# Pool engine: the remainder subtraction split into a core routine and a slot wrapper, plus a new prologue order for the first four groups and the second tile's gathers

A Trainium2 kernel in raw Bass, reviewed for correctness before it was run.

## The reference

~~~python
import numpy as np
import jax
import jax.numpy as jnp
def _softmax(x, axis=-1):
    return jax.nn.softmax(x, axis=axis)
def _gelu(x):
    return jax.nn.gelu(x, approximate=True)
def _silu(x):
    return jax.nn.silu(x)
def _sigmoid(x):
    return jax.nn.sigmoid(x)
def _layernorm(x, axis=-1, eps=1e-05):
    m = jnp.mean(x, axis=axis, keepdims=True)
    v = jnp.var(x, axis=axis, keepdims=True)
    return (x - m) / jnp.sqrt(v + eps)
def _scatter_add(tgt, idx, src, axis=0):
    return tgt.at[idx].add(src)
def _segment_sum(src, seg, n):
    return jax.ops.segment_sum(src, seg, n)
kernel_name = 'mk_dlrm_tower_d1_rec_r8_035604'
def setup_inputs(seed: int=0):
    np.random.seed(seed)
    _w = jnp.asarray
    def _rec_inputs():
        import jax
        import jax.numpy as jnp
        _tk = jax.random.key(seed)
        dense_ctx = jax.random.normal(jax.random.fold_in(_tk, 190), (2048, 16), jnp.float32)
        ids = jnp.stack([jax.random.randint(jax.random.fold_in(_tk, 200 + f), (2048,), 0, v, jnp.int32) for f, v in enumerate([1250, 1250, 1250, 1250, 1250, 1000, 1250, 1000, 125000, 1250, 1250, 1250, 125000, 1250, 125000, 1250, 1000, 12500, 125000, 12500, 125000, 12500, 125000, 1000, 1000, 12500, 1000, 1250, 125000, 125000, 125000, 1250, 1000, 1250, 12500, 1250, 125000, 1000, 1250])], axis=1)
        tbl_0 = 0.05 * jax.random.normal(jax.random.fold_in(_tk, 500 + 0), (1250, 16), jnp.float32)
        tbl_1 = 0.05 * jax.random.normal(jax.random.fold_in(_tk, 500 + 1), (1250, 16), jnp.float32)
        tbl_2 = 0.05 * jax.random.normal(jax.random.fold_in(_tk, 500 + 2), (1250, 16), jnp.float32)
        tbl_3 = 0.05 * jax.random.normal(jax.random.fold_in(_tk, 500 + 3), (1250, 16), jnp.float32)
        tbl_4 = 0.05 * jax.random.normal(jax.random.fold_in(_tk, 500 + 4), (1250, 16), jnp.float32)
        tbl_5 = 0.05 * jax.random.normal(jax.random.fold_in(_tk, 500 + 5), (1000, 16), jnp.float32)
        tbl_6 = 0.05 * jax.random.normal(jax.random.fold_in(_tk, 500 + 6), (1250, 16), jnp.float32)
        tbl_7 = 0.05 * jax.random.normal(jax.random.fold_in(_tk, 500 + 7), (1000, 16), jnp.float32)
        tbl_8 = 0.05 * jax.random.normal(jax.random.fold_in(_tk, 500 + 8), (125000, 16), jnp.float32)
        tbl_9 = 0.05 * jax.random.normal(jax.random.fold_in(_tk, 500 + 9), (1250, 16), jnp.float32)
        tbl_10 = 0.05 * jax.random.normal(jax.random.fold_in(_tk, 500 + 10), (1250, 16), jnp.float32)
        tbl_11 = 0.05 * jax.random.normal(jax.random.fold_in(_tk, 500 + 11), (1250, 16), jnp.float32)
        tbl_12 = 0.05 * jax.random.normal(jax.random.fold_in(_tk, 500 + 12), (125000, 16), jnp.float32)
        tbl_13 = 0.05 * jax.random.normal(jax.random.fold_in(_tk, 500 + 13), (1250, 16), jnp.float32)
        tbl_14 = 0.05 * jax.random.normal(jax.random.fold_in(_tk, 500 + 14), (125000, 16), jnp.float32)
        tbl_15 = 0.05 * jax.random.normal(jax.random.fold_in(_tk, 500 + 15), (1250, 16), jnp.float32)
        tbl_16 = 0.05 * jax.random.normal(jax.random.fold_in(_tk, 500 + 16), (1000, 16), jnp.float32)
        tbl_17 = 0.05 * jax.random.normal(jax.random.fold_in(_tk, 500 + 17), (12500, 16), jnp.float32)
        tbl_18 = 0.05 * jax.random.normal(jax.random.fold_in(_tk, 500 + 18), (125000, 16), jnp.float32)
        tbl_19 = 0.05 * jax.random.normal(jax.random.fold_in(_tk, 500 + 19), (12500, 16), jnp.float32)
        tbl_20 = 0.05 * jax.random.normal(jax.random.fold_in(_tk, 500 + 20), (125000, 16), jnp.float32)
        tbl_21 = 0.05 * jax.random.normal(jax.random.fold_in(_tk, 500 + 21), (12500, 16), jnp.float32)
        tbl_22 = 0.05 * jax.random.normal(jax.random.fold_in(_tk, 500 + 22), (125000, 16), jnp.float32)
        tbl_23 = 0.05 * jax.random.normal(jax.random.fold_in(_tk, 500 + 23), (1000, 16), jnp.float32)
        tbl_24 = 0.05 * jax.random.normal(jax.random.fold_in(_tk, 500 + 24), (1000, 16), jnp.float32)
        tbl_25 = 0.05 * jax.random.normal(jax.random.fold_in(_tk, 500 + 25), (12500, 16), jnp.float32)
        tbl_26 = 0.05 * jax.random.normal(jax.random.fold_in(_tk, 500 + 26), (1000, 16), jnp.float32)
        tbl_27 = 0.05 * jax.random.normal(jax.random.fold_in(_tk, 500 + 27), (1250, 16), jnp.float32)
        tbl_28 = 0.05 * jax.random.normal(jax.random.fold_in(_tk, 500 + 28), (125000, 16), jnp.float32)
        tbl_29 = 0.05 * jax.random.normal(jax.random.fold_in(_tk, 500 + 29), (125000, 16), jnp.float32)
        tbl_30 = 0.05 * jax.random.normal(jax.random.fold_in(_tk, 500 + 30), (125000, 16), jnp.float32)
        tbl_31 = 0.05 * jax.random.normal(jax.random.fold_in(_tk, 500 + 31), (1250, 16), jnp.float32)
        tbl_32 = 0.05 * jax.random.normal(jax.random.fold_in(_tk, 500 + 32), (1000, 16), jnp.float32)
        tbl_33 = 0.05 * jax.random.normal(jax.random.fold_in(_tk, 500 + 33), (1250, 16), jnp.float32)
        tbl_34 = 0.05 * jax.random.normal(jax.random.fold_in(_tk, 500 + 34), (12500, 16), jnp.float32)
        tbl_35 = 0.05 * jax.random.normal(jax.random.fold_in(_tk, 500 + 35), (1250, 16), jnp.float32)
        tbl_36 = 0.05 * jax.random.normal(jax.random.fold_in(_tk, 500 + 36), (125000, 16), jnp.float32)
        tbl_37 = 0.05 * jax.random.normal(jax.random.fold_in(_tk, 500 + 37), (1000, 16), jnp.float32)
        tbl_38 = 0.05 * jax.random.normal(jax.random.fold_in(_tk, 500 + 38), (1250, 16), jnp.float32)
        _rk = jax.random.fold_in(_tk, 7)
        W_top1 = 0.0693375 * jax.random.normal(jax.random.fold_in(_tk, 801), (208, 512), jnp.float32)
        W_top2 = 0.0441942 * jax.random.normal(jax.random.fold_in(_tk, 802), (512, 256), jnp.float32)
        W_top3 = 0.0625 * jax.random.normal(jax.random.fold_in(_tk, 803), (256, 1), jnp.float32)
        b_top1 = jnp.zeros((512,), jnp.float32)
        b_top2 = jnp.zeros((256,), jnp.float32)
        return (dense_ctx, ids, tbl_0, tbl_1, tbl_2, tbl_3, tbl_4, tbl_5, tbl_6, tbl_7, tbl_8, tbl_9, tbl_10, tbl_11, tbl_12, tbl_13, tbl_14, tbl_15, tbl_16, tbl_17, tbl_18, tbl_19, tbl_20, tbl_21, tbl_22, tbl_23, tbl_24, tbl_25, tbl_26, tbl_27, tbl_28, tbl_29, tbl_30, tbl_31, tbl_32, tbl_33, tbl_34, tbl_35, tbl_36, tbl_37, tbl_38, W_top1, b_top1, W_top2, b_top2, W_top3)
    dense_ctx, ids, tbl_0, tbl_1, tbl_2, tbl_3, tbl_4, tbl_5, tbl_6, tbl_7, tbl_8, tbl_9, tbl_10, tbl_11, tbl_12, tbl_13, tbl_14, tbl_15, tbl_16, tbl_17, tbl_18, tbl_19, tbl_20, tbl_21, tbl_22, tbl_23, tbl_24, tbl_25, tbl_26, tbl_27, tbl_28, tbl_29, tbl_30, tbl_31, tbl_32, tbl_33, tbl_34, tbl_35, tbl_36, tbl_37, tbl_38, W_top1, b_top1, W_top2, b_top2, W_top3 = _rec_inputs()
    def _L0_rec_setup():
        import jax, jax.numpy as jnp
        import numpy as np
        key = jax.random.key(seed)
        k1, k2, k3 = jax.random.split(key, 3)
        B, F0, D = (1024, 39, 16)
        L = 128
        hash_x = jax.random.normal(k1, (B, F0, D), dtype=jnp.float32)
        W0 = jax.random.normal(k2, (F0 * F0, L), dtype=jnp.float32) * 0.05
        W1 = jax.random.normal(k3, (F0 * (L // 2), L), dtype=jnp.float32) * 0.05
        return {'hash_x': hash_x, 'W0': W0, 'W1': W1}
    _L0_rec_all = _L0_rec_setup()
    _L0_rec_in = {k: v for k, v in _L0_rec_all.items() if k in ('W0', 'W1')}
    del _L0_rec_all
    return {'dense_ctx': dense_ctx, 'ids': ids, 'tbl_0': tbl_0, 'tbl_1': tbl_1, 'tbl_2': tbl_2, 'tbl_3': tbl_3, 'tbl_4': tbl_4, 'tbl_5': tbl_5, 'tbl_6': tbl_6, 'tbl_7': tbl_7, 'tbl_8': tbl_8, 'tbl_9': tbl_9, 'tbl_10': tbl_10, 'tbl_11': tbl_11, 'tbl_12': tbl_12, 'tbl_13': tbl_13, 'tbl_14': tbl_14, 'tbl_15': tbl_15, 'tbl_16': tbl_16, 'tbl_17': tbl_17, 'tbl_18': tbl_18, 'tbl_19': tbl_19, 'tbl_20': tbl_20, 'tbl_21': tbl_21, 'tbl_22': tbl_22, 'tbl_23': tbl_23, 'tbl_24': tbl_24, 'tbl_25': tbl_25, 'tbl_26': tbl_26, 'tbl_27': tbl_27, 'tbl_28': tbl_28, 'tbl_29': tbl_29, 'tbl_30': tbl_30, 'tbl_31': tbl_31, 'tbl_32': tbl_32, 'tbl_33': tbl_33, 'tbl_34': tbl_34, 'tbl_35': tbl_35, 'tbl_36': tbl_36, 'tbl_37': tbl_37, 'tbl_38': tbl_38, 'W_top1': W_top1, 'b_top1': b_top1, 'W_top2': W_top2, 'b_top2': b_top2, 'W_top3': W_top3, 'L0_rec_W0': _L0_rec_in['W0'], 'L0_rec_W1': _L0_rec_in['W1']}
def reference(dense_ctx, ids, tbl_0, tbl_1, tbl_2, tbl_3, tbl_4, tbl_5, tbl_6, tbl_7, tbl_8, tbl_9, tbl_10, tbl_11, tbl_12, tbl_13, tbl_14, tbl_15, tbl_16, tbl_17, tbl_18, tbl_19, tbl_20, tbl_21, tbl_22, tbl_23, tbl_24, tbl_25, tbl_26, tbl_27, tbl_28, tbl_29, tbl_30, tbl_31, tbl_32, tbl_33, tbl_34, tbl_35, tbl_36, tbl_37, tbl_38, W_top1, b_top1, W_top2, b_top2, W_top3, L0_rec_W0, L0_rec_W1):
    import jax
    import jax.numpy as jnp
    def _L0_rec_ref(hash_x, W0, W1):
        import jax, jax.numpy as jnp
        import numpy as np
        x0 = hash_x
        B, F0, D = x0.shape
        L = W0.shape[1]
        z0 = jnp.einsum('bid,bjd->bdij', x0, x0).reshape(B, D, F0 * F0)
        cur0 = jax.nn.relu(jnp.einsum('bdk,kl->bld', z0, W0))
        next_h, direct0 = jnp.split(cur0, 2, axis=1)
        Fk = next_h.shape[1]
        z1 = jnp.einsum('bid,bjd->bdij', x0, next_h).reshape(B, D, F0 * Fk)
        cur1 = jax.nn.relu(jnp.einsum('bdk,kl->bld', z1, W1))
        result = jnp.concatenate([direct0, cur1], axis=1)
        return jnp.sum(result, axis=-1)
    e = jnp.stack([tbl_0[ids[:, 0]], tbl_1[ids[:, 1]], tbl_2[ids[:, 2]], tbl_3[ids[:, 3]], tbl_4[ids[:, 4]], tbl_5[ids[:, 5]], tbl_6[ids[:, 6]], tbl_7[ids[:, 7]], tbl_8[ids[:, 8]], tbl_9[ids[:, 9]], tbl_10[ids[:, 10]], tbl_11[ids[:, 11]], tbl_12[ids[:, 12]], tbl_13[ids[:, 13]], tbl_14[ids[:, 14]], tbl_15[ids[:, 15]], tbl_16[ids[:, 16]], tbl_17[ids[:, 17]], tbl_18[ids[:, 18]], tbl_19[ids[:, 19]], tbl_20[ids[:, 20]], tbl_21[ids[:, 21]], tbl_22[ids[:, 22]], tbl_23[ids[:, 23]], tbl_24[ids[:, 24]], tbl_25[ids[:, 25]], tbl_26[ids[:, 26]], tbl_27[ids[:, 27]], tbl_28[ids[:, 28]], tbl_29[ids[:, 29]], tbl_30[ids[:, 30]], tbl_31[ids[:, 31]], tbl_32[ids[:, 32]], tbl_33[ids[:, 33]], tbl_34[ids[:, 34]], tbl_35[ids[:, 35]], tbl_36[ids[:, 36]], tbl_37[ids[:, 37]], tbl_38[ids[:, 38]]], axis=1)
    z = _L0_rec_ref(e, L0_rec_W0, L0_rec_W1)
    z = z.reshape(z.shape[0], -1)
    h = jnp.concatenate([z, dense_ctx], axis=1)
    h = jnp.maximum(h @ W_top1 + b_top1, 0.0)
    h = jnp.maximum(h @ W_top2 + b_top2, 0.0)
    y = h @ W_top3
    return y
_drawn_inputs = setup_inputs
def setup_inputs(seed=0):
    import zlib
    import numpy as np
    out = dict(_drawn_inputs(seed))
    spreads = {'b_top1': (0.0, 0.8), 'b_top2': (0.0, 0.449)}
    factors = {'tbl_0': 8.0,
     'tbl_1': 8.0,
     'tbl_2': 8.0,
     'tbl_3': 8.0,
     'tbl_4': 8.0,
     'tbl_5': 8.0,
     'tbl_6': 8.0,
     'tbl_7': 8.0,
     'tbl_8': 8.0,
     'tbl_9': 8.0,
     'tbl_10': 8.0,
     'tbl_11': 8.0,
     'tbl_12': 8.0,
     'tbl_13': 8.0,
     'tbl_14': 8.0,
     'tbl_15': 8.0,
     'tbl_16': 8.0,
     'tbl_17': 8.0,
     'tbl_18': 8.0,
     'tbl_19': 8.0,
     'tbl_20': 8.0,
     'tbl_21': 8.0,
     'tbl_22': 8.0,
     'tbl_23': 8.0,
     'tbl_24': 8.0,
     'tbl_25': 8.0,
     'tbl_26': 8.0,
     'tbl_27': 8.0,
     'tbl_28': 8.0,
     'tbl_29': 8.0,
     'tbl_30': 8.0,
     'tbl_31': 8.0,
     'tbl_32': 8.0,
     'tbl_33': 8.0,
     'tbl_34': 8.0,
     'tbl_35': 8.0,
     'tbl_36': 8.0,
     'tbl_37': 8.0,
     'tbl_38': 8.0,
     'L0_rec_W1': 8.0}
    for name, (base, spread) in spreads.items():
        noise = np.random.default_rng([zlib.crc32(name.encode()), seed]).standard_normal(out[name].shape)
        drawn = base * np.exp(spread * noise) if base else spread * noise
        out[name] = jnp.asarray(drawn.astype(out[name].dtype))
    for name, factor in factors.items():
        out[name] = (out[name] * factor).astype(out[name].dtype)
    return out
~~~

## The kernel before

This version passed the check below.

~~~python
from contextlib import ExitStack
import numpy as np
import concourse.bass as bass
from concourse import mybir
B, F, D = 2048, 39, 16
L, H = 128, 64
DENSE = 16
M1, M2 = 512, 256
MLP_COLS = 512
TILE = 128
TILES = B // TILE
DQ = 4
CHUNK = DQ * TILE
Q = D // DQ
GF = 10
FP = 4 * GF
R0 = 3
ROWS0 = R0 * F
PAIRS0 = [(b, v) for b in range(4) for v in range(2) if 6 * b + 3 * v < (F + 1) // 2]
A1, J1, T1, V1 = 8, 16, 5, 4
N0 = len(PAIRS0)
WAYS0 = ["ff", "ff", "fd", "d"]
WAYS1 = ["ppfd"] * T1
GROUPS = [("B", b, w) for b, w in enumerate(WAYS0)] + [("O", t, w) for t, w in enumerate(WAYS1)]
LAST_GROUPS = GROUPS[4:]
FIRST_O, LAST_B = 4, 3
NG = len(GROUPS)
AHEAD = 4
ZRING = 6
PRING, DRING = 4, 4
COPIES = [("xs", 0, 1, 5), ("a", 0, 3, 7), ("a", 1, 4, 8), ("v", 0, 6, 10), ("v", 1, 7, 11), ("v", 2, 8, 12), ("v", 3, 8, 12)]
LAST_COPIES = [(kind, v, min(before, NG - 2), NG - 1) for kind, v, before, step in COPIES if kind == "v"]
NC = len(COPIES)
C_FIRST = 3 + NC
GATHERS = [{4: 1, 5: 1, 6: 1, 8: 8}, {8: 6}, {4: 1, 5: 1, 6: 1, 8: 8}, {4: 1, 5: 1, 6: 1, 8: 8}]
EARLY = sum(sum(g.values()) for g in GATHERS[1:])
SPLIT = [(6, 5), (8, 7)]
H_HIGH_AT = 7
H_AFTER = 7
SUM0_AFTER = 8
SUM1_AFTER = 4
def has(group, way):
    return way is None or ("d" in group[2] and len(group[2]) > 1 if way == "both" else way in group[2])
assert EARLY + sum(GATHERS[0].values()) == F
assert [len(w) for w in WAYS0] == [sum(b == k for b, _ in PAIRS0) for k in range(4)] and all(len(w) == V1 for w in WAYS1)
assert NG * Q % ZRING == 0 and NG * Q % AHEAD == 0 and NC * Q % 2 == 0
assert sum(has(g, "p") for g in GROUPS) * Q % PRING == 0 and sum(has(g, "d") for g in GROUPS) * Q % DRING == 0
def part_row(p, f):
    return 32 * (f // GF) + GF * p + f % GF
def rows0(b, v):
    return min(R0, (F + 1) // 2 - 6 * b - 3 * v) * F
def rows1(t):
    return min(A1, -(-(F - t) // T1)) * J1
def rows_of(group):
    kind, b, ways = group
    return rows1(b) if kind == "O" else min(rows0(b, v) for v in range(len(ways)))
def count_at(i, q, j, way=None, groups=GROUPS):
    n = lambda gs: sum(has(g, way) for g in gs)
    return i * (n(GROUPS) * Q) + (n(GROUPS[:4]) + n(GROUPS) * q + n(groups[:j]))
def copy_at(i, q, k):
    return i * (NC * Q) + (C_FIRST + NC * q + k)
def freed_at(i, q, j, way, ring, groups):
    order = GROUPS * 2 + groups[:j]
    back = [k for k, g in enumerate(reversed(order)) if has(g, way)][ring - 1]
    return count_at(i, q, j) - back
def groups_of(q, last):
    return LAST_GROUPS if last and q == Q - 1 else GROUPS
def copies_of(q, last):
    return COPIES if not last or q < Q - 2 else LAST_COPIES if q == Q - 2 else []
def run_ahead(i, q, last):
    at = [(i, q, j, groups_of(q, last)) for j in range(AHEAD, len(groups_of(q, last)))]
    if q < Q - 1:
        return at + [(i, q + 1, j, groups_of(q + 1, last)) for j in range(AHEAD)]
    return at if last else at + [(i + 1, 0, j, GROUPS) for j in range(AHEAD)]
def build(nc, ids, tables, sel_x, sel_h, w0a, w0b, w1, dense_t, wt1a, wt1b, wt2, wt3, b1, b2, out):
    f32, f32r, bf16, i32 = mybir.dt.float32, mybir.dt.float32r, mybir.dt.bfloat16, mybir.dt.int32
    ALU, ACT = mybir.AluOpType, mybir.ActivationFunctionType
    ctx = ExitStack()
    with ctx:
        sb = lambda name, shape, dt: ctx.enter_context(nc.sbuf_tensor(name, shape, dt))
        sem = lambda name: ctx.enter_context(nc.semaphore(name))
        selx = sb("selx", [128, sel_x.shape[1]], bf16)
        selh0 = sb("selh0", [128, V1 * 128], f32)
        selh = sb("selh", [128, V1 * 128], f32r)
        w0 = sb("w0", [ROWS0, N0, L], f32)
        w1s = sb("w1s", [128, T1, V1, L], f32)
        w0h, w0l = sb("w0h", [ROWS0, N0, L], f32r), sb("w0l", [ROWS0, N0, L], f32r)
        w1h, w1l = sb("w1h", [128, T1, V1, L], f32r), sb("w1l", [128, T1, V1, L], f32r)
        wt1a_s = sb("wt1a_s", [H + DENSE, M1], f32)
        wt1b_s = sb("wt1b_s", [L, M1], f32)
        wt2_s = sb("wt2_s", [128, M1 // 128, M2], f32)
        wt3_s = sb("wt3_s", [128, M2 // 128], f32)
        b1_s = sb("b1_s", [128, M1 // 128], f32)
        b2_s = sb("b2_s", [128, M2 // 128], f32)
        ids_a = sb("ids_a", [128, EARLY], i32)
        ids_b = sb("ids_b", [128, F - EARLY], i32)
        emb = sb("emb", [128, FP, D], f32)
        rest = sb("rest", [128, FP, D], f32)
        parts = sb("parts", [128, D, 128], bf16)
        xs = sb("xs", [128, Q, CHUNK], bf16)
        aa = sb("aa", [ROWS0, 2, CHUNK], f32)
        hh = sb("hh", [128, CHUNK], f32r)
        vv = sb("vv", [128, 2, V1, CHUNK], f32)
        zz = sb("zz", [128, ZRING, V1 - 1, CHUNK], f32)
        ph = sb("ph", [128, PRING, 2, CHUNK], f32r)
        pl = sb("pl", [128, PRING, 2, CHUNK], f32r)
        dh = sb("dh", [128, DRING, CHUNK], f32r)
        dl = sb("dl", [128, DRING, CHUNK], f32r)
        sum0 = sb("sum0", [H, CHUNK], f32)
        sum1 = sb("sum1", [128, CHUNK], f32)
        half0 = sb("half0", [H, CHUNK // 2], f32)
        half1 = sb("half1", [128, CHUNK // 2], f32)
        feat0 = sb("feat0", [H + DENSE, B], f32)
        feat1 = sb("feat1", [L, B], f32)
        w0t = zz[0:ROWS0, 0, :, :].rearrange("p v c -> p (v c)")[:, 0:N0 * L].rearrange("p (n l) -> p n l", l=L)
        m1, m2 = zz[:, 0:M1 // 128, 0, :], zz[:, 0:M2 // 128, 1, :]
        ys = sb("ys", [1, B], f32)
        ps = lambda name: ctx.enter_context(nc.psum_tensor(name, [128, 512], f32))
        spread = [ps(f"spread{k}") for k in range(AHEAD)]
        copied = [ps(f"copied{k}") for k in range(2)]
        cur0, cur1 = ps("cur0"), ps("cur1")
        mlp_banks = [*spread, *copied]
        consts_in, w1_in, mlp_in = sem("consts_in"), sem("w1_in"), sem("mlp_in")
        ida_in, idb_in = sem("ida_in"), sem("idb_in")
        gathers_begun = sem("gathers_begun")
        rows_a_in, rows_b_in = sem("rows_a_in"), sem("rows_b_in")
        zeroed = sem("zeroed")
        weights_ready = sem("weights_ready")
        w0_high, w0_split, w1_high, w1_split = sem("w0_high"), sem("w0_split"), sem("w1_high"), sem("w1_split")
        high_split = sem("high_split")
        low_split = sem("low_split")
        copies_made, copies_taken = sem("copies_made"), sem("copies_taken")
        spreads_made, products_made = sem("spreads_made"), sem("products_made")
        bank_read = sem("bank_read")
        high_p, high_d = sem("high_p"), sem("high_d")
        low_p, low_d = sem("low_p"), sem("low_d")
        groups_done = sem("groups_done")
        h_high, h_ready = sem("h_high"), sem("h_ready")
        sums0_made = sem("sums0_made")
        sums1_made = sem("sums1_made")
        folds_made = sem("folds_made")
        m1_done, m1_relu, m2_done, m2_relu = sem("m1_done"), sem("m1_relu"), sem("m2_done"), sem("m2_relu")
        y_done, y_taken = sem("y_done"), sem("y_taken")
        out_sent = sem("out_sent")
        CONSTS, MLPS = 4, 7
        SELA = 0
        SELB = SELA + 2 * ROWS0
        SELO = SELB + 4 * ROWS0
        SELI = SELO + T1 * 128
        as_bf16 = lambda bank: bank[:, :].bitcast(bf16)
        by_field = lambda x: x[:, :, :].rearrange("s (g r) d -> s g r d", g=4)
        z_of = lambda i, q, j: count_at(0, q, j) % ZRING
        p_of = lambda i, q, j, groups: count_at(0, q, j, "p", groups) % PRING
        d_of = lambda i, q, j, groups: count_at(0, q, j, "d", groups) % DRING
        bank_of = lambda i, q, j: count_at(0, q, j) % AHEAD
        def part(p):
            return parts[:, :, :].rearrange("s d (g r) -> s g r d", g=4)[:, :, GF * p:GF * p + GF, :]
        number = lambda b, way: sum(has(g, way) for g in GROUPS[:b])
        with nc.Block() as block:
            @block.sync
            def _(sp):
                sp.dma_start(ids_a[:, :], ids[0:TILE, 0:EARLY]).then_inc(ida_in, 16)
                sp.dma_start(ids_b[:, :], ids[0:TILE, EARLY:F]).then_inc(idb_in, 16)
                sp.dma_start(w0[:, :, :], w0a).then_inc(consts_in, 16)
                sp.dma_start(w0t, w0b).then_inc(consts_in, 16)
                sp.dma_start(selx[:, :], sel_x).then_inc(consts_in, 16)
                sp.dma_start(selh0[:, :], sel_h).then_inc(consts_in, 16)
                sp.dma_start(w1s[:, :, :, :], w1).then_inc(w1_in, 16)
                sp.dma_start(feat0[H:H + DENSE, :], dense_t).then_inc(mlp_in, 16)
                sp.dma_start(wt1a_s[:, :], wt1a).then_inc(mlp_in, 16)
                sp.dma_start(wt1b_s[:, :], wt1b).then_inc(mlp_in, 16)
                sp.dma_start(wt2_s[:, :, :], wt2).then_inc(mlp_in, 16)
                sp.dma_start(wt3_s[:, :], wt3).then_inc(mlp_in, 16)
                sp.dma_start(b1_s[:, :], b1).then_inc(mlp_in, 16)
                sp.dma_start(b2_s[:, :], b2).then_inc(mlp_in, 16)
                sp.wait_ge(rows_a_in, 16 * EARLY)
                sp.dma_start(ids_a[:, :], ids[TILE:2 * TILE, 0:EARLY]).then_inc(ida_in, 16)
                sp.wait_ge(rows_b_in, 16 * (F - EARLY))
                sp.dma_start(ids_b[:, :], ids[TILE:2 * TILE, EARLY:F]).then_inc(idb_in, 16)
                with sp.Fori(0, TILES - 1) as i:
                    sp.wait_ge(rows_a_in, i * (16 * EARLY) + 2 * 16 * EARLY)
                    sp.dma_start(ids_a[:, :], ids[bass.ds(i * TILE + 2 * TILE, TILE), 0:EARLY]).then_inc(ida_in, 16)
                    sp.wait_ge(rows_b_in, i * (16 * (F - EARLY)) + 2 * 16 * (F - EARLY))
                    sp.dma_start(ids_b[:, :], ids[bass.ds(i * TILE + 2 * TILE, TILE), EARLY:F]).then_inc(idb_in, 16)
                sp.wait_ge(idb_in, 16 * (TILES + 1))
                sp.wait_ge(rows_a_in, 16 * EARLY * (TILES + 1))
                sp.wait_ge(rows_b_in, 16 * (F - EARLY) * (TILES + 1))
                sp.wait_ge(y_taken, B // MLP_COLS + 1)
                sp.dma_start(out, ys[:, :]).then_inc(out_sent, 16)
                sp.wait_ge(out_sent, 16)
            @block.gpsimd
            def _(pool):
                def gather(t, first, end):
                    for f in range(first, end):
                        if f in (0, EARLY):
                            pool.wait_ge(idb_in if f else ida_in, t * 16 + 16)
                            if f == 0 and not (isinstance(t, int) and t == 0):
                                pool.wait_ge(low_split, t * 2 - 1)
                            pool.sem_inc(gathers_begun, 1)
                        at = ids_b[:, f - EARLY:f - EARLY + 1] if f >= EARLY else ids_a[:, f:f + 1]
                        nc.gpsimd.indirect_dma_start(emb[:, f, :], None, tables[f],
                                                     bass.IndirectOffsetOnAxis(ap=at, axis=0)).then_inc(rows_b_in if f >= EARLY else rows_a_in, 16)
                def fold(t, sums, half, feat, rows, made, ready, done):
                    pool.wait_ge(made, ready)
                    nc.gpsimd.tensor_tensor(half[0:rows, :], sums[0:rows, 0:CHUNK // 2], sums[0:rows, CHUNK // 2:CHUNK],
                                            ALU.add).then_inc(folds_made, 1)
                    pool.wait_ge(folds_made, done - 1)
                    nc.gpsimd.tensor_tensor(feat[0:rows, bass.ds(t * TILE, TILE)], half[0:rows, 0:TILE],
                                            half[0:rows, TILE:2 * TILE], ALU.add).then_inc(folds_made, 1)
                def fold0(t):
                    fold(t, sum0, half0, feat0, H, sums0_made, t * 4 + 4, t * 4 + 3)
                def fold1(t):
                    fold(t, sum1, half1, feat1, L, sums1_made, t * 4 + 5, t * 4 + 5)
                def rests(i, q, j, groups):
                    group = groups[j]
                    n, rows, z, p = group[2].count("p"), rows_of(group), z_of(i, q, j), p_of(i, q, j, groups)
                    if n:
                        pool.wait_ge(high_p, count_at(i, q, j, "p", groups) + 1)
                        nc.gpsimd.tensor_tensor(pl[0:rows, p, 0:n, :], zz[0:rows, z, 0:n, :],
                                                ph[0:rows, p, 0:n, :].bitcast(f32), ALU.subtract).then_inc(low_p, 1)
                def slot(i, q, first=False, last=False):
                    f = sum(sum(g.values()) for g in (GATHERS[1:] if q == 0 else GATHERS[1:q]))
                    for n, at in enumerate(run_ahead(i, q, last)):
                        rests(*at)
                        if q == Q - 1 and n == 0:
                            fold0(i)
                        if q == 0 and n + AHEAD == SUM1_AFTER + 1 and not first:
                            fold1(i - 1)
                        more = GATHERS[q].get(n + AHEAD, 0)
                        if more and not last:
                            gather(i + (2 if q else 1), f, f + more)
                            f += more
                nc.gpsimd.memset(emb[:, F:FP, :], 0.0).then_inc(folds_made, 1)
                nc.gpsimd.memset(parts[:, :, :], 0.0).then_inc(zeroed, 1)
                gather(0, 0, F)
                gather(1, 0, EARLY)
                for j in range(AHEAD):
                    rests(0, 0, j, GROUPS)
                slot(0, 0, first=True)
                with pool.Fori(0, TILES - 1) as i:
                    for q in range(1, Q):
                        slot(i, q)
                    slot(i + 1, 0)
                for q in range(1, Q):
                    slot(TILES - 1, q, last=True)
                fold1(TILES - 1)
            @block.scalar
            def _(act):
                def split_part(t, n):
                    if n:
                        act.wait_ge(low_split, t * 2 + 1)
                        nc.scalar.activation(part(1), by_field(rest), ACT.Copy).then_inc(high_split, 1)
                        return
                    act.wait_ge(rows_a_in, t * (16 * EARLY) + 16 * EARLY)
                    act.wait_ge(rows_b_in, t * (16 * (F - EARLY)) + 16 * (F - EARLY))
                    nc.scalar.activation(part(0), by_field(emb), ACT.Copy).then_inc(high_split, 1)
                def take(kind, k, c, bank, chunk):
                    act.wait_ge(copies_made, c + 1)
                    if kind == "xs":
                        to, of = xs[:, chunk % Q, :], as_bf16(copied[bank])[:, 0:CHUNK]
                    elif kind == "a":
                        to, of = aa[:, k, :], copied[bank][0:ROWS0, :]
                    else:
                        to, of = vv[:, chunk % 2, k, :], copied[bank][:, :]
                    nc.scalar.activation(to, of, ACT.Copy).then_inc(copies_taken, 1)
                def h_rounded(n_done):
                    act.wait_ge(groups_done, n_done)
                    nc.scalar.activation(hh[H:L, :], cur0[H:L, :], ACT.Relu).then_inc(h_high, 1)
                def rounded(group, u, z, p, d, bank, p_free=None, d_free=None):
                    n, rows = group[2].count("p"), rows_of(group)
                    if n or "d" in group[2]:
                        act.wait_ge(products_made, u + 1)
                    if n:
                        if p_free is not None:
                            act.wait_ge(groups_done, p_free)
                        nc.scalar.activation(ph[0:rows, p, 0:n, :], zz[0:rows, z, 0:n, :], ACT.Copy).then_inc(high_p, 1)
                    if "d" in group[2]:
                        if d_free is not None:
                            act.wait_ge(groups_done, d_free)
                        nc.scalar.activation(dh[0:rows, d, :], spread[bank][0:rows, :], ACT.Copy).then_inc(high_d, 1)
                def slot_rounded(i, q, j, groups):
                    rounded(groups[j], count_at(i, q, j), z_of(i, q, j), p_of(i, q, j, groups), d_of(i, q, j, groups), bank_of(i, q, j),
                            freed_at(i, q, j, "p", PRING, groups), freed_at(i, q, j, "d", DRING, groups))
                def slot(i, q, last=False):
                    for n, at in enumerate(run_ahead(i, q, last)):
                        if n + AHEAD == H_HIGH_AT and groups_of(q, last) is GROUPS:
                            act.wait_ge(copies_made, copy_at(i, q, 0))
                            h_rounded(count_at(i, q, LAST_B) + 1)
                        slot_rounded(*at)
                        for k, (kind, v, _, step) in enumerate(copies_of(q, last)):
                            if step != n + AHEAD:
                                continue
                            if kind == "a" and v == 0:
                                act.wait_ge(products_made, count_at(i, q, LAST_B) + 1)
                            if kind == "v" and v == 0:
                                act.wait_ge(products_made, count_at(i, q, 0))
                            take(kind, v, copy_at(i, q, k), copy_at(0, q, k) % 2, q + (1 if kind == "v" else 2))
                        for part_no in range(2):
                            if q == 1 and not last and n + AHEAD == SPLIT[part_no][1]:
                                act.wait_ge(copies_made, copy_at(i, 1, 0) + 1)
                                split_part(i + 1, part_no)
                act.wait_ge(weights_ready, 1)
                nc.scalar.activation(w0h[:, :, :], w0[:, :, :], ACT.Copy).then_inc(w0_high, 1)
                act.wait_ge(w1_in, 16)
                nc.scalar.activation(w1h[:, :, :, :], w1s[:, :, :, :], ACT.Copy).then_inc(w1_high, 1)
                act.wait_ge(zeroed, 1)
                split_part(0, 0)
                split_part(0, 1)
                take("xs", 0, 0, 0, 0)
                take("a", 0, 1, 1, 0)
                take("a", 1, 2, 0, 0)
                take("xs", 0, 3, 1, 1)
                for b in range(4):
                    rounded(GROUPS[b], b, b, number(b, "p"), number(b, "d"), b)
                h_rounded(4)
                act.wait_ge(products_made, 4)
                for k, (kind, v, _, _) in list(enumerate(COPIES))[1:]:
                    take(kind, v, 3 + k, (3 + k) % 2, 0)
                for j in range(AHEAD):
                    rounded(GROUPS[j], 4 + j, z_of(0, 0, j), p_of(0, 0, j, GROUPS), d_of(0, 0, j, GROUPS), bank_of(0, 0, j))
                slot(0, 0)
                with act.Fori(0, TILES - 1) as i:
                    for q in range(1, Q):
                        slot(i, q)
                    slot(i + 1, 0)
                for q in range(1, Q):
                    slot(TILES - 1, q, last=True)
                act.wait_ge(mlp_in, 16 * MLPS)
                act.sem_inc(y_taken, 1)
                with act.Fori(0, B // MLP_COLS) as c:
                    for m in range(M1 // 128):
                        act.wait_ge(m1_done, c * (M1 // 128) + (m + 1))
                        nc.scalar.activation(m1[:, m, :], mlp_banks[m][:, :], ACT.Relu, bias=b1_s[:, m:m + 1]).then_inc(m1_relu, 1)
                    for m in range(M2 // 128):
                        act.wait_ge(m2_done, c * (M2 // 128) + (m + 1))
                        nc.scalar.activation(m2[:, m, :], mlp_banks[4 + m][:, :], ACT.Relu, bias=b2_s[:, m:m + 1]).then_inc(m2_relu, 1)
                    act.wait_ge(y_done, c + 1)
                    nc.scalar.activation(ys[0:1, bass.ds(c * MLP_COLS, MLP_COLS)], cur0[0:1, :], ACT.Copy).then_inc(y_taken, 1)
            @block.vector
            def _(dve):
                def product(group, u, z, bank, taken, chunk, reads):
                    kind, b, ways = group
                    rows = rows_of(group)
                    dve.wait_ge(spreads_made, u + 1)
                    dve.wait_ge(copies_taken, taken)
                    other = aa[0:rows, :, :] if kind == "B" else vv[0:rows, chunk % 2, :, :]
                    n = len(ways) - ways.count("d")
                    if n:
                        one = spread[bank][0:rows, :].unsqueeze(1).to_broadcast([rows, n, CHUNK])
                        last = nc.vector.tensor_tensor(zz[0:rows, z, 0:n, :], one, other[:, 0:n, :], ALU.mult)
                    if "d" in ways:
                        if n:
                            last.then_inc(bank_read, 1)
                            dve.wait_ge(bank_read, reads)
                        last = nc.vector.tensor_tensor(spread[bank][0:rows, :], spread[bank][0:rows, :], other[:, n, :], ALU.mult)
                    last.then_inc(products_made, 1)
                def rest_of(group, number, d, bank):
                    rows = rows_of(group)
                    if "d" in group[2]:
                        dve.wait_ge(high_d, number + 1)
                        nc.vector.tensor_tensor(dl[0:rows, d, :], spread[bank][0:rows, :], dh[0:rows, d, :].bitcast(f32),
                                                ALU.subtract).then_inc(low_d, 1)
                def split_rest(t, n):
                    dve.wait_ge(high_split, t * 2 + (n + 1))
                    if n == 0:
                        nc.vector.tensor_tensor(by_field(rest), by_field(emb), part(0), ALU.subtract).then_inc(low_split, 1)
                    else:
                        nc.vector.tensor_tensor(part(2), by_field(rest), part(1), ALU.subtract).then_inc(low_split, 1)
                def h_rest(number):
                    dve.wait_ge(h_high, number)
                    nc.vector.scalar_tensor_tensor(out=hh[0:H, :], in0=cur0[H:L, :], scalar=0.0, in1=hh[H:L, :].bitcast(f32),
                                                   op0=ALU.max, op1=ALU.subtract).then_inc(h_ready, 1)
                def add_up(sums, cur, rows, first, free, made):
                    if first:
                        if free is not None:
                            dve.wait_ge(folds_made, free)
                        nc.vector.tensor_scalar(sums[0:rows, :], cur[0:rows, :], 0.0, None, ALU.max).then_inc(made, 1)
                    else:
                        nc.vector.scalar_tensor_tensor(out=sums[0:rows, :], in0=cur[0:rows, :], scalar=0.0, in1=sums[0:rows, :],
                                                       op0=ALU.max, op1=ALU.add).then_inc(made, 1)
                def slot_product(i, q, j, groups):
                    free = count_at(i, q, j) - (ZRING - 1)
                    if not isinstance(free, int) or free > 0:
                        dve.wait_ge(groups_done, free)
                    if groups is LAST_GROUPS:
                        taken = copy_at(i, Q - 2, len(LAST_COPIES))
                    else:
                        taken = copy_at(i, q - 1, 3) if groups[j][0] == "B" else copy_at(i, q - 1, NC)
                    product(groups[j], count_at(i, q, j), z_of(i, q, j), bank_of(i, q, j), taken, q,
                            count_at(i, q, j, "both", groups) + 1)
                def slot_rest(i, q, j, groups):
                    rest_of(groups[j], count_at(i, q, j, "d", groups), d_of(i, q, j, groups), bank_of(i, q, j))
                def slot(i, q, first=False, last=False):
                    groups = groups_of(q, last)
                    before = (i, q, AHEAD - 1, groups)
                    for n, at in enumerate(run_ahead(i, q, last)):
                        slot_product(*at)
                        slot_rest(*before)
                        before = at
                        if n + AHEAD == H_AFTER and groups is GROUPS:
                            h_rest(i * Q + (q + 2))
                        for part_no in range(2):
                            if q == 1 and not last and n + AHEAD == SPLIT[part_no][0]:
                                split_rest(i + 1, part_no)
                        if n + AHEAD == SUM0_AFTER and groups is GROUPS:
                            add_up(sum0, cur0, H, q == Q - 1, i * 4 + 3, sums0_made)
                        if n + AHEAD == (SUM1_AFTER if groups is GROUPS else AHEAD) and not first:
                            finish(i if q else i - 1, (q - 1) % Q, GROUPS)
                    if groups is LAST_GROUPS:
                        slot_rest(*before)
                    if groups is LAST_GROUPS:
                        finish(i, q, groups)
                def finish(i, q, groups):
                    dve.wait_ge(groups_done, count_at(i, q, len(groups) - 1) + 1)
                    add_up(sum1, cur1, L, q == 0, i * 4 + 1, sums1_made)
                dve.wait_ge(consts_in, 16 * CONSTS)
                nc.vector.tensor_tensor(w0[:, :, :], w0[:, :, :], w0t, ALU.add).then_inc(weights_ready, 1)
                nc.vector.tensor_copy(selh[:, :], selh0[:, :]).then_inc(weights_ready, 1)
                dve.wait_ge(w0_high, 1)
                nc.vector.tensor_tensor(w0l[:, :, :], w0[:, :, :], w0h[:, :, :].bitcast(f32), ALU.subtract).then_inc(w0_split, 1)
                dve.wait_ge(w1_high, 1)
                nc.vector.tensor_tensor(w1l[:, :, :, :], w1s[:, :, :, :], w1h[:, :, :, :].bitcast(f32), ALU.subtract).then_inc(w1_split, 1)
                split_rest(0, 0)
                split_rest(0, 1)
                for b in range(4):
                    product(GROUPS[b], b, b, b, 3, 0, number(b, "both") + 1)
                    rest_of(GROUPS[b], number(b, "d"), number(b, "d"), b)
                h_rest(1)
                add_up(sum0, cur0, H, True, None, sums0_made)
                dve.sem_inc(sums1_made, 1)
                for j in range(AHEAD):
                    slot_product(0, 0, j, GROUPS)
                    if j:
                        slot_rest(0, 0, j - 1, GROUPS)
                slot(0, 0, first=True)
                with dve.Fori(0, TILES - 1) as i:
                    for q in range(1, Q):
                        slot(i, q)
                    slot(i + 1, 0)
                for q in range(1, Q):
                    slot(TILES - 1, q, last=True)
            @block.tensor
            def _(pe):
                def make_copy(kind, k, bank, chunk):
                    x = xs[:, chunk % Q, :]
                    if kind == "xs":
                        for d in range(DQ):
                            last = nc.tensor.transpose(as_bf16(copied[bank])[:, d * TILE:(d + 1) * TILE],
                                                       parts[:, (chunk % Q) * DQ + d, :], selx[:, SELI:SELI + 128])
                    elif kind == "a":
                        last = nc.tensor.matmul(copied[bank][0:ROWS0, :], selx[:, SELA + k * ROWS0:SELA + (k + 1) * ROWS0], x,
                                                start=True, stop=True)
                    else:
                        last = nc.tensor.matmul(copied[bank][:, :], selh[:, k * 128:(k + 1) * 128], hh[:, :], start=True, stop=True)
                    last.then_inc(copies_made, 1)
                def make_spread(group, bank, chunk):
                    kind, b, _ = group
                    at, rows = (SELB + b * ROWS0, ROWS0) if kind == "B" else (SELO + b * 128, 128)
                    nc.tensor.matmul(spread[bank][0:rows, :], selx[:, at:at + rows], xs[:, chunk % Q, :],
                                     start=True, stop=True).then_inc(spreads_made, 1)
                def contract(group, u, z, p_at, d_at, p_before, d_before):
                    kind, b, ways = group
                    rows = rows_of(group)
                    acc = cur0 if kind == "B" else cur1
                    first = group in (GROUPS[0], GROUPS[FIRST_O])
                    final = group in (GROUPS[LAST_B], GROUPS[-1])
                    terms = []
                    for v in sorted(range(len(ways)), key=lambda v: ("fdp".index(ways[v]), v)):
                        if kind == "B":
                            k = PAIRS0.index((b, v))
                            w, wh, wl = w0[:, k, :], w0h[:, k, :], w0l[:, k, :]
                        else:
                            w, wh, wl = w1s[:, b, v, :], w1h[:, b, v, :], w1l[:, b, v, :]
                        if ways[v] == "f":
                            terms.append((w, zz[:, z, v, :], (products_made, u + 1)))
                        else:
                            if ways[v] == "d":
                                high, low, ready = dh[:, d_at, :], dl[:, d_at, :], (low_d, d_before + 1)
                            else:
                                high, low, ready = ph[:, p_at, v, :], pl[:, p_at, v, :], (low_p, p_before + 1)
                            terms += [(wh, high, ready), (wl, high, None), (wh, low, None)]
                    for n, (w, x, ready) in enumerate(terms):
                        if ready:
                            pe.wait_ge(*ready)
                        last = nc.tensor.matmul(acc[:, :], w[0:rows, :], x[0:rows, :], start=first and n == 0,
                                                stop=final and n == len(terms) - 1)
                    last.then_inc(groups_done, 1)
                def slot_copy(i, q, k, kind, v):
                    c = copy_at(i, q, k)
                    pe.wait_ge(copies_taken, c - 1)
                    if kind == "xs" and q == 2:
                        pe.wait_ge(low_split, i * 2 + 4)
                    if kind == "a" and v == 0:
                        pe.wait_ge(copies_taken, copy_at(i, q, 0) + 1)
                    if kind == "v" and v == 0:
                        pe.wait_ge(h_ready, i * Q + (q + 2))
                    make_copy(kind, v, copy_at(0, q, k) % 2, q + 2)
                def slot_spread(i, q, j, groups, used):
                    if has(used[3][used[2]], "d"):
                        pe.wait_ge(low_d, count_at(used[0], used[1], used[2], "d", used[3]) + 1)
                    else:
                        pe.wait_ge(products_made, count_at(*used[:3]) + 1)
                    make_spread(groups[j], bank_of(i, q, j), q + 1 if groups[j][0] == "B" else q)
                def slot(i, q, last=False):
                    groups = groups_of(q, last)
                    spreads = dict(enumerate(run_ahead(i, q, last)))
                    for j, group in enumerate(groups):
                        if j in spreads:
                            slot_spread(*spreads[j], (i, q, j, groups))
                        for k, (kind, v, before, _) in enumerate(copies_of(q, last)):
                            if before == j:
                                slot_copy(i, q, k, kind, v)
                        if group == GROUPS[0]:
                            pe.wait_ge(sums0_made, i * 4 + (q + 1))
                        if group == GROUPS[FIRST_O]:
                            pe.wait_ge(sums1_made, i * 4 + (q + 1))
                        contract(group, count_at(i, q, j), z_of(i, q, j), p_of(i, q, j, groups), d_of(i, q, j, groups),
                                 count_at(i, q, j, "p", groups), count_at(i, q, j, "d", groups))
                pe.wait_ge(weights_ready, 2)
                pe.wait_ge(low_split, 2)
                make_copy("xs", 0, 0, 0)
                pe.wait_ge(copies_taken, 1)
                make_copy("a", 0, 1, 0)
                make_copy("a", 1, 0, 0)
                for b in range(4):
                    make_spread(GROUPS[b], b, 0)
                pe.wait_ge(copies_taken, 2)
                make_copy("xs", 0, 1, 1)
                pe.wait_ge(w0_split, 1)
                for b in range(4):
                    contract(GROUPS[b], b, b, number(b, "p"), number(b, "d"), number(b, "p"), number(b, "d"))
                for k, (kind, v, _, _) in list(enumerate(COPIES))[1:]:
                    pe.wait_ge(copies_taken, max(C_FIRST - NC + k - 1, 4))
                    if kind == "v":
                        pe.wait_ge(h_ready, 1)
                    make_copy(kind, v, (C_FIRST - NC + k) % 2, 1)
                pe.wait_ge(products_made, 4)
                pe.wait_ge(low_d, number(4, "d"))
                for j in range(AHEAD):
                    make_spread(GROUPS[j], bank_of(0, 0, j), 1)
                pe.wait_ge(w1_split, 1)
                slot(0, 0)
                with pe.Fori(0, TILES - 1) as i:
                    for q in range(1, Q):
                        slot(i, q)
                    slot(i + 1, 0)
                for q in range(1, Q):
                    slot(TILES - 1, q, last=True)
                pe.wait_ge(mlp_in, 16 * MLPS)
                pe.wait_ge(folds_made, 4 * TILES + 1)
                with pe.Fori(0, B // MLP_COLS) as c:
                    cols = bass.ds(c * MLP_COLS, MLP_COLS)
                    for m in range(M1 // 128):
                        nc.tensor.matmul(mlp_banks[m][:, :], wt1a_s[:, m * 128:(m + 1) * 128], feat0[:, cols], start=True, stop=False)
                        nc.tensor.matmul(mlp_banks[m][:, :], wt1b_s[:, m * 128:(m + 1) * 128], feat1[:, cols],
                                         start=False, stop=True).then_inc(m1_done, 1)
                    for k in range(M1 // 128):
                        pe.wait_ge(m1_relu, c * (M1 // 128) + (k + 1))
                        for m in range(M2 // 128):
                            last = nc.tensor.matmul(mlp_banks[4 + m][:, :], wt2_s[:, k, m * 128:(m + 1) * 128], m1[:, k, :],
                                                    start=k == 0, stop=k == M1 // 128 - 1)
                            if k == M1 // 128 - 1:
                                last.then_inc(m2_done, 1)
                    pe.wait_ge(y_taken, c + 1)
                    for k in range(M2 // 128):
                        pe.wait_ge(m2_relu, c * (M2 // 128) + (k + 1))
                        last = nc.tensor.matmul(cur0[0:1, :], wt3_s[:, k:k + 1], m2[:, k, :], start=k == 0, stop=k == M2 // 128 - 1)
                    last.then_inc(y_done, 1)
def _indices():
    w0a = np.full((ROWS0, N0), -1)
    w0b = np.full((ROWS0, N0), -1)
    for p, (b, v) in enumerate(PAIRS0):
        for m in range(rows0(b, v)):
            r, i = divmod(m, F)
            x, y = (i - 3 * v) % F, (i + 6 * b + r) % F
            w0a[m, p] = x * F + y
            if x != y:
                w0b[m, p] = y * F + x
    w1 = np.full((128, T1 * V1), -1)
    for t in range(T1):
        for v in range(V1):
            for m in range(rows1(t)):
                a, j = divmod(m, J1)
                w1[m, t * V1 + v] = (T1 * a + t) * H + J1 * v + j
    return w0a, w0b, w1
def _selections():
    x = np.zeros((128, 2 * ROWS0 + 4 * ROWS0 + T1 * 128 + 128), np.float32)
    at = 0
    for v in range(2):
        for m in range(ROWS0):
            for p in range(3):
                x[part_row(p, (m % F - 3 * v) % F), at + m] = 1
        at += ROWS0
    for b in range(4):
        for m in range(ROWS0):
            for p in range(3):
                x[part_row(p, (m % F + 6 * b + m // F) % F), at + m] = 1
        at += ROWS0
    for t in range(T1):
        for m in range(rows1(t)):
            for p in range(3):
                x[part_row(p, T1 * (m // J1) + t), at + m] = 1
        at += 128
    x[:, at:] = np.eye(128)
    h = np.zeros((128, V1 * 128), np.float32)
    for v in range(V1):
        for m in range(128):
            h[J1 * v + m % J1, v * 128 + m] = h[H + J1 * v + m % J1, v * 128 + m] = 1
    return x, h
def kernel(**inputs):
    import ml_dtypes
    import concourse.bacc as _bacc
    from concourse.bass_utils import run_bass_kernel_spmd as _run
    get = lambda n: np.asarray(inputs[n])
    def rows(w, at):
        out = w[np.maximum(at, 0)]
        out[at < 0] = 0
        return np.ascontiguousarray(out)
    w0a, w0b, w1 = _indices()
    sel_x, sel_h = _selections()
    wt1 = get("W_top1")
    wl0 = np.concatenate([get("L0_rec_W0")[:, H:], get("L0_rec_W0")[:, :H]], axis=1)
    arrays = {
        "ids": np.concatenate([get("ids"), np.zeros((TILE, F), get("ids").dtype)], axis=0),
        **{f"tbl_{f}": get(f"tbl_{f}") for f in range(F)},
        "sel_x": sel_x.astype(ml_dtypes.bfloat16), "sel_h": sel_h,
        "w0a": rows(wl0, w0a), "w0b": rows(wl0, w0b), "w1": rows(get("L0_rec_W1"), w1).reshape(128, T1, V1, L),
        "dense_t": np.ascontiguousarray(get("dense_ctx").T),
        "wt1a": np.concatenate([wt1[:L - H], wt1[L - H + L:]], axis=0), "wt1b": wt1[L - H:L - H + L],
        "wt2": get("W_top2").reshape(M1 // 128, 128, M2).transpose(1, 0, 2),
        "wt3": get("W_top3").reshape(M2 // 128, 128).T,
        "b1": get("b_top1").reshape(M1 // 128, 128).T, "b2": get("b_top2").reshape(M2 // 128, 128).T,
    }
    arrays = {n: np.ascontiguousarray(a) for n, a in arrays.items()}
    nc = _bacc.Bacc("TRN2", target_bir_lowering=False, num_devices=1)
    d = {n: nc.dram_tensor(f"in_{n}", a.shape, mybir.dt.from_np(a.dtype), kind="ExternalInput").ap() for n, a in arrays.items()}
    out = nc.dram_tensor("out_y", (B, 1), mybir.dt.float32, kind="ExternalOutput").ap()
    build(nc, d["ids"], [d[f"tbl_{f}"] for f in range(F)], d["sel_x"], d["sel_h"], d["w0a"], d["w0b"], d["w1"], d["dense_t"],
          d["wt1a"], d["wt1b"], d["wt2"], d["wt3"], d["b1"], d["b2"], out.rearrange("b one -> one b"))
    r = _run(nc, [{f"in_{n}": a for n, a in arrays.items()}], core_ids=[0])
    return r.results[0]["out_y"]
~~~

## The change

The Pool routine that subtracts the rounded high part from a product is rewritten to take the group, its ring positions and the count of earlier "p" groups. This lets it serve the prologue's four "B" groups as well as the steady slots. The slots reach it through a thin wrapper, `slot_rests`. In the prologue the second tile's early gathers are issued in two runs, with the remainders of the first four groups between them, so that any "p" way in those groups is served before the rest of the gathers are queued.

~~~diff
--- before.py
+++ after.py
@@ -210,19 +210,20 @@
                 def fold0(t):
                     fold(t, sum0, half0, feat0, H, sums0_made, t * 4 + 4, t * 4 + 3)
                 def fold1(t):
                     fold(t, sum1, half1, feat1, L, sums1_made, t * 4 + 5, t * 4 + 5)
-                def rests(i, q, j, groups):
-                    group = groups[j]
-                    n, rows, z, p = group[2].count("p"), rows_of(group), z_of(i, q, j), p_of(i, q, j, groups)
+                def rests(group, z, p, before):
+                    n, rows = group[2].count("p"), rows_of(group)
                     if n:
-                        pool.wait_ge(high_p, count_at(i, q, j, "p", groups) + 1)
+                        pool.wait_ge(high_p, before + 1)
                         nc.gpsimd.tensor_tensor(pl[0:rows, p, 0:n, :], zz[0:rows, z, 0:n, :],
                                                 ph[0:rows, p, 0:n, :].bitcast(f32), ALU.subtract).then_inc(low_p, 1)
+                def slot_rests(i, q, j, groups):
+                    rests(groups[j], z_of(i, q, j), p_of(i, q, j, groups), count_at(i, q, j, "p", groups))
                 def slot(i, q, first=False, last=False):
                     f = sum(sum(g.values()) for g in (GATHERS[1:] if q == 0 else GATHERS[1:q]))
                     for n, at in enumerate(run_ahead(i, q, last)):
-                        rests(*at)
+                        slot_rests(*at)
                         if q == Q - 1 and n == 0:
                             fold0(i)
                         if q == 0 and n + AHEAD == SUM1_AFTER + 1 and not first:
                             fold1(i - 1)
@@ -232,11 +233,14 @@
                             f += more
                 nc.gpsimd.memset(emb[:, F:FP, :], 0.0).then_inc(folds_made, 1)
                 nc.gpsimd.memset(parts[:, :, :], 0.0).then_inc(zeroed, 1)
                 gather(0, 0, F)
-                gather(1, 0, EARLY)
+                gather(1, 0, 12)
+                for b in range(4):
+                    rests(GROUPS[b], b, number(b, "p"), number(b, "p"))
+                gather(1, 12, EARLY)
                 for j in range(AHEAD):
-                    rests(0, 0, j, GROUPS)
+                    slot_rests(0, 0, j, GROUPS)
                 slot(0, 0, first=True)
                 with pool.Fori(0, TILES - 1) as i:
                     for q in range(1, Q):
                         slot(i, q)
~~~

## The check

The check is the build for the chip, then a run in the instruction-level simulator with its race detector on. The run must end, and the outputs must be finite and agree with the reference within bounds. The ways it can end:

A. it passes
B. a data race: two accesses to the same memory (SBUF, PSUM or DRAM) that nothing orders, a PSUM bank conflict among them
C. a semaphore race: a wait that different increments can meet, or an increment or clear that is not ordered with a wait and can change what the wait sees
D. deadlock or hang: instructions wait on each other for ever, whether the build finds the cycle, the simulator stops, or the run times out
E. NaN or inf turns up in an output or on the way
F. wrong values: finite, but they differ from the reference by more than the check allows
G. a read of memory that was never written or still holds another tile's data, or an access out of bounds
H. the build refuses the kernel: no space, an operand or instruction that the hardware rules do not allow, or a check of the builder such as low-precision accumulation
I. the chip stops the program with an error

## The review, before the run

**What the change emits.** The first question is which instructions differ. `WAYS0 = ["ff", "ff", "fd", "d"]` is untouched and holds no "p". In `rests(GROUPS[b], b, number(b, "p"), number(b, "p"))` the count `n = group[2].count("p")` is therefore 0 for all four `b`. The body under `if n:` is skipped, so the new loop adds no wait on `high_p`, no subtraction and no increment of `low_p`.

**The split gather.** `EARLY` is 6 + 11 + 11 = 28. `gather(1, 0, 12)` followed by `gather(1, 12, EARLY)` covers fields 0..11 and 12..27, each once.
- The waits and the `gathers_begun` increment sit under `if f in (0, EARLY)`. Field 0 takes that branch in the first call. The second call starts at 12 and ends at 27, so it does not take it.
- The guard on `emb` reuse, `pool.wait_ge(low_split, t * 2 - 1)` with value 1, still precedes every tile 1 gather on the same queue. DVE reaches that value only after `rest = emb - part(0)`, and that subtraction waits on `high_split`, so ScalarE's read of `emb` is also finished.
- `rows_a_in` still gains 28 × 16 for tile 1, which matches `16 * EARLY` per tile in SyncE and ScalarE.
- Tile 1's remaining 11 fields still come from `slot(0, 0)`, starting at `f = 28`.

**`low_p` and `high_p` counts.** `slot_rests` passes `count_at(i, q, j, "p", groups)` as `before`, and the wait is `before + 1`, the same value as earlier.
- The prologue call for `j` in 0..3 covers "B" groups and emits nothing.
- `slot(0, 0)` gives 5 subtractions.
- The 15 loop trips give 20 each, so 300.
- The last three slots give 5, 5 + 4 and 1, so 15.
- The total is 320, which is 16 tiles × 20. ScalarE makes the same number of `high_p` increments, and TensorE's waits `(low_p, p_before + 1)` use the same numbering.

**Rings `ph`, `pl` and `zz`.** `z_of` and `p_of` are called with the same arguments as before. ScalarE holds back each `ph` overwrite with `freed_at(..., "p", PRING, ...)` on `groups_done`. The `pl` write follows it through `high_p`. DVE holds back `zz` reuse with `count_at - (ZRING - 1)`. The ScalarE and DVE lines did not change, and Pool's wait on `high_p` keeps its value.

**Names and call sites.** Both former calls with four arguments are now `slot_rests(*at)` and `slot_rests(0, 0, j, GROUPS)`, and no other Pool code calls `rests`. `number` is a lambda in `build`, defined before the block, and nothing in the Pool function rebinds it. DVE's `rest_of` and `slot_rest` are separate functions.

**Eager expression.** `count_at(i, q, j, "p", groups)` is now formed even when a group has no "p", including with a loop variable. It is then unused. DVE's `slot_rest` already does the same with "d" for "ff" groups, and `contract`'s callers do it for both ways, so this use has a precedent in the passing version.

**Deadlock.** No new wait is emitted, so Pool cannot stall between the two gather runs on ScalarE or DVE.

**Shapes, operands and numerics.** The subtraction still works on `[rows, n, CHUNK]` slices of `zz`, `ph` and `pl`, all in SBUF, so Pool touches no PSUM. `rows_of` is evaluated for all four "B" groups without an error; for `b = 3` it gives 78. No arithmetic changed, so the error against the reference stays as it was.

**Least trusted place.** It is the prologue loop over `range(4)`. If a "p" way were placed in `WAYS0`, the loop would carry real waits, and its `p` index and count would have to agree with ScalarE's `rounded(GROUPS[b], b, b, number(b, "p"), ...)`. They do agree by formula. In this version the loop is empty, and the Pool stream is instruction for instruction the earlier one.

Chances: A 97%, B 0.5%, C 0.5%, D 0.5%, E 0.2%, F 0.5%, G 0.2%, H 0.5%, I 0.1%.

Forecast: A

## The result

The version passed the check.

## Why

**The new loop emits nothing.** The prologue call is `rests(GROUPS[b], b, number(b, "p"), number(b, "p"))` for the first four groups. Their ways come from `WAYS0 = ["ff", "ff", "fd", "d"]`, which holds no "p". So `n` is 0 each time, and everything under `if n:` is skipped: no wait on `high_p`, no subtraction, no increment of `low_p`. `rows_of(group)` is still evaluated, and it is plain arithmetic.

**The cut in the gathers loses no field.** `EARLY` is 6 + 11 + 11 = 28. `gather(1, 0, 12)` and `gather(1, 12, EARLY)` issue fields 0..11 and 12..27 in the old order.
- The guards sit under `if f in (0, EARLY)`, so field 0 takes them in the first run and the second run takes none. That run stands behind the first on the same queue, so the guards still cover it.
- The guard on `emb` is `pool.wait_ge(low_split, t * 2 - 1)`, value 1 for tile 1. DVE reaches 1 only with `rest = emb - part(0)`, which itself waits for ScalarE's copy of `emb`.
- Tile 1 still adds 28 × 16 = 448 to `rows_a_in`, as ScalarE's `t * (16 * EARLY) + 16 * EARLY` expects.

A second run starting at 13 would have left `rows_a_in` at 880 where ScalarE's wait for tile 1 needs 896. Tile 2's gathers, the next to raise `rows_a_in`, stand in Pool order behind a remainder whose `high_p` increment ScalarE issues only after that split. ScalarE would wait on Pool and Pool on ScalarE: a deadlock (not run). A second run starting at 11 would have added 16 too many, so the wait could be met with a gather still in flight (not run).

**The steady numbering is the old one.** `slot_rests` passes `count_at(i, q, j, "p", groups)` and `rests` waits for `before + 1`, the former value. Subtractions come to 5 in `slot(0, 0)`, 15 × 20 in the loop, and 5 + 9 + 1 in the last three slots: 320, or 20 per tile. Dropping the `+ 1` would have let Pool read a `ph` slot before ScalarE wrote it (not run).

**The rings keep their order.** ScalarE waits on `groups_done` through `freed_at(i, q, j, "p", PRING, groups)` before it reuses `ph`. Pool's write of `pl` follows that copy through `high_p`, so TensorE has finished with the old `pl` as well.

**The call sites match the new signature.** Old and new `rests` both take four arguments, so a call left as `rests(0, 0, j, GROUPS)` would not fail on the count of arguments. It would index an integer at `group[2]` and stop the build in Python (not run). Both old calls now go through `slot_rests`.

The version before passed the same check, and the Pool instruction stream is the same one. The pass therefore does not settle whether the prologue loop is right with a "p" in `WAYS0`. Nor does it show that 12 is a good place for the cut, since no work stands in the gap.

## On a chip

Nothing shown ran on a chip, either before or after the change. By the code, Pool issues the same instructions in the same order, so the change adds no new question there. Whatever was open for the earlier version on a chip stays open.

## The review in hindsight

The review was right, and its first step decided it: "the count `n = group[2].count("p")` is therefore 0 for all four `b`." From that line the prologue loop has no waits and no writes. Only the cut in the gathers and the refactored arguments were left to check. It closed the first with field ranges and the `f in (0, EARLY)` branch, and the second with the same `before + 1` and a total of 320.

It also noticed that `count_at` is now formed for groups without a "p", and found the same practice in DVE's `slot_rest` and TensorE's `slot`, both of which had passed.

One sentence is loose. After the two converted calls it says "no other Pool code calls `rests`", yet the new prologue loop calls it directly, with the new arguments. The review had already treated that call in its first paragraph, so nothing hung on the slip.

## What to carry to other kernels

When a change adds a call to a helper that acts only under a condition, evaluate the condition with the actual tables first; the new code may emit nothing. When a run of DMAs is cut in two, check that the ranges join without gap or overlap, that guards tied to particular indices fire once and in front of both parts, and that the semaphore total still meets its waits. A pass over code that emitted nothing is no evidence for the case it was written to serve.
